# A change to a kernel

A Trainium2 kernel in raw Bass. Each change is traced through the code before it is run; then its result is given, and at the end why.

## The inputs

From the reference program:

~~~python
kernel_name = 'mk_adj_preln_d4_adj_r2_cad9c5'
~~~

The reference program's inputs, by name, type and shape:

~~~text
x: float32 [16, 512, 128]
adj: float32 [512, 512]
L0_gnn_W1: float32 [128, 128]
L0_gnn_b1: float32 [128]
L0_gnn_W2: float32 [128, 128]
L0_gnn_b2: float32 [128]
L1_gnn_Wg0: float32 [128, 128]
L1_gnn_bg0: float32 [128]
L1_gnn_Wg1: float32 [128, 128]
L1_gnn_bg1: float32 [128]
L1_gnn_Wih: float32 [4, 512, 128]
L1_gnn_Whh: float32 [4, 512, 128]
L1_gnn_bih: float32 [4, 512]
L1_gnn_bhh: float32 [4, 512]
L2_gnn_W1: float32 [256, 128]
L2_gnn_b1: float32 [256]
L2_gnn_g1: float32 [256]
L2_gnn_be1: float32 [256]
L2_gnn_W2: float32 [128, 256]
L2_gnn_b2: float32 [128]
L2_gnn_g2: float32 [128]
L2_gnn_be2: float32 [128]
L3_gnn_Wqkv: float32 [128, 384]
L3_gnn_Wo: float32 [128, 128]
~~~

## The kernel

This version passes the check below. Parts that the changes do not touch are left out, as marked.

~~~python
from contextlib import ExitStack, contextmanager
import concourse.bass as bass
from concourse import mybir
F32=mybir.dt.float32
BF16=mybir.dt.bfloat16
ALU=mybir.AluOpType
ACT=mybir.ActivationFunctionType
AX=mybir.AxisListType
P=128
N=512
NT=N//P
class Steps:
    def __init__(self, sem, base=0):
        self.sem, self.base, self.n = sem, base, 0
    def inc(self, ins):
        self.n += 1
        ins.then_inc(self.sem, 1)
# ... lines 18 to 21 left out
def constants(nc, sem, ident, ones, below, sub):
    filled=sem("filled"); shaped=sem("shaped")
    with nc.Block() as block:
        @block.gpsimd
        def _(pool):
# ... lines 27 to 31 left out
            nc.gpsimd.affine_select(out=sub[:],in_=sub[:],compare_op=ALU.is_equal,fill=0.0,base=-1,pattern=[[P,NT],[-1,N]],channel_multiplier=1).then_inc(shaped,1)
# ... lines 33 to 35 left out
        sb1=lambda n,s: c.enter_context(nc.sbuf_tensor(n,s,F32))
# ... lines 37 to 108 left out
PANEL=8
DELTA=1e-12
TINY=1e-30
def panel_block(p): return PANEL*p//P
def panel_lag(p): return (5,4,4,3)[panel_block(p)]
def update_from(p): return (1,1,2,2)[panel_block(p)]
def version(m):
    v=0
    while PANEL*(v+1)+panel_lag(v)<=m: v+=1
    return v
def slot(m):
    return PANEL-1-m%PANEL if m//PANEL%2==0 else PANEL+m%PANEL
def pending(m):
    s=[slot(q) for q in range(max(1,PANEL*version(m)),m)]
    return (min(s),max(s)+1) if s else None
def copies_of(v):
    return sum(NT-panel_block(p) for p in range(v))
def update_tile(m):
    p=m//PANEL-1
    if p<0: return None
    t=panel_block(p)+m%PANEL-update_from(p)
    return (p,t) if m%PANEL>=update_from(p) and t<NT else None
def ends_panel(m): return m>=PANEL and m%PANEL==0
def regime(m):
# ... lines 133 to 145 stand in the diff
    return (NT-1,copies_of(p)) if b+m%PANEL-update_from(p)<NT-1 else (b,copies_of(p)+1)
def tridiagonalise(nc, sem, psum, ident, ones, below, sub, A0, A1_, V, tau, esub):
    with ExitStack() as c:
# ... lines 149 to 155 stand in the diff
        gta=sb1("pairs_rows",[P,N]); gtb=sb1("pairs_rows_neg",[P,N])
        x_ready=sem("x_ready"); turned_ready=sem("pairs_turned_ready"); nrm_ready=sem("norm_part_ready"); gp_ready=sem("pair_parts_ready"); h_ready=sem("sign_ready"); sh_ready=sem("signed_unit_ready"); xm_ready=sem("x_below_ready"); u_ready=sem("beta_ready"); y_ready=sem("y_ready"); c_ready=sem("A_col_ready"); dp_ready=sem("dot_parts_ready"); kap_ready=sem("kappa_ready"); pc_ready=sem("p_col_ready"); w_ready=sem("w_ready"); ds=sem("dve_step"); e_ready=sem("unit_col_ready")
        xrow_ps=sem("xrow_ps"); s2_ps=sem("s2_ps"); sel_ps=sem("rows_ps"); g_ps=sem("pair_dots_ps"); Ax_ps=sem("Ax_ps"); r_ready=sem("inverse_norm_ready"); dot_ps=sem("u_dots_ps"); master=sem("A_in_psum"); gt_ps=sem("pairs_rows_ps"); up_ps=sem("A_updated_ps"); rest_ps=sem("rest_ps")
        root=sem("root"); t2_ready=sem("twice_norm_ready"); s_ready=sem("shift_ready"); ub_ready=sem("bu_ready"); ubh_ready=sem("half_bu_ready"); kept=sem("refl_kept"); gt_copied=sem("pairs_rows_copied"); A_copied=sem("A_copied"); squares=sem("rest_squares")
        MA=psum[0:4]; XR,GT=psum[4:6]
        LAST=N-1; PANELS=N//PANEL; TAIL=(NT-1)*P
        NORM=psum[6]; ROWS=psum[7][:,ROW0-2:ROW0+2+2*SLOTS]
        swapped=lambda a: a.rearrange("p (s e) -> p s e",e=2)[:,:,::-1]
        in_pairs=lambda a: a.rearrange("p (s e) -> p s e",e=2)
# ... lines 165 to 171 stand in the diff
        with nc.Block() as block:
            @block.tensor
            def _(pe):
                pe.wait_ge(x_ready,1)
                for t in range(NT):
                    nc.tensor.matmul(MA[t][:],ident[:],A0[:,t,:],start=True,stop=True).then_inc(master,1)
                def streamed(m, count):
                    t,copies=still_tile(m)
                    if count and copies: pe.wait_ge(A_copied,copies)
                    for _ in range(count):
                        nc.tensor.matmul(psum[t][:],still[:,0:P],still[:],start=False,stop=True,skip_group_check=True)
                def transposed(p):
                    pe.wait_ge(turned_ready,p+1)
                    if p<P//PANEL: pe.wait_ge(y_ready,PANEL*(p+1))
                    for t in range(panel_block(p),NT):
                        ins=nc.tensor.transpose(GT[0:32+SLOTS,t*P:(t+1)*P],turned[:,t,:],ident[:])
                    ins.then_inc(gt_ps,1)
                def updated(p, t):
                    c0=PANEL*p
                    pe.wait_ge(gt_copied,2*p+2)
                    pe.wait_ge(A_copied,copies_of(p))
                    nc.tensor.matmul(MA[t][:,c0:N],gta[:,t*P:(t+1)*P],gtb[:,c0:N],start=False,stop=True,skip_group_check=True).then_inc(up_ps,1)
                def pivot(m): return ident[:,m%P:m%P+1].broadcast_to([P,P])
                def row_selected(m, t):
# ... lines 196 to 218 stand in the diff
                    if r<3:
                        if r==2: product(m,NT-1)
                        else:
                            for t in range(b,NT):
# ... lines 223 to 237 stand in the diff
                        else:
                            pe.wait_ge(y_ready,m)
# ... lines 240 to 260 stand in the diff
                updated(p,NT-1)
                for t in range(NT):
                    pe.wait_ge(squares,t+1)
                    ins=nc.tensor.matmul(XR[:],ones[:],dsub[:,t,:],start=t==0,stop=t==NT-1)
                ins.then_inc(rest_ps,1)
            @block.scalar
            def _(act):
                def pairs_turned(p):
                    lo=G_+SLOTS*(p%2); sl=slice(panel_block(p),NT)
                    act.wait_ge(w_ready,PANEL*(p+1)-1); act.wait_ge(ub_ready,PANEL*(p+1)-1)
                    nc.scalar.copy(turned[:,sl,0:SLOTS],XG[:,sl,lo:lo+SLOTS])
                    nc.scalar.activation(turned[:,sl,32:32+SLOTS].rearrange("p t (s e) -> p t s e",e=2),XG[:,sl,lo:lo+SLOTS].rearrange("p t (s e) -> p t s e",e=2)[:,:,:,::-1],ACT.Copy,scale=-1.0).then_inc(turned_ready,1)
                def rows_copied(p):
                    c0=panel_block(p)*P
                    act.wait_ge(gt_ps,p+1)
                    nc.scalar.copy(gta[0:SLOTS,c0:N],GT[0:SLOTS,c0:N]).then_inc(gt_copied,1)
                    nc.scalar.copy(gtb[0:SLOTS,c0:N],GT[32:32+SLOTS,c0:N]).then_inc(gt_copied,1)
                def tile_copied(p, t):
                    c0=PANEL*(p-p%2)
                    act.wait_ge(up_ps,copies_of(p)+(t-panel_block(p)+1))
                    nc.scalar.copy(A[(p+1)%2][:,t,c0:N],MA[t][:,c0:N]).then_inc(A_copied,1)
                def reflector_kept(q):
                    nc.scalar.copy(tau[:,q-1:q],s[:,q%2,T0:T0+1]).then_inc(kept,1)
                    nc.scalar.copy(esub[:,q-1:q],s[:,q%2,S_:S_+1]).then_inc(kept,1)
                for m in range(1,N):
                    i=m-1; b=m//P; sl=slice(b,NT); u=m%2; U_=G_+2*slot(m); wide=b<NT-1; r=regime(m)
# ... lines 287 to 293 stand in the diff
                    ins=nc.scalar.activation(xm[:,b:b+1],XG[:,b,X_:X_+1],ACT.Copy,scale=below[:,b,i:i+1])
                    if wide: ins=nc.scalar.copy(xm[:,b+1:NT],XG[:,b+1:NT,X_])
                    ins.then_inc(xm_ready,1)
                    if r==0:
                        act.wait_ge(r_ready,m)
                        nc.scalar.activation(s[:,u,T2:T2+1],norm2(m),ACT.Identity,scale=s[:,u,R:R+1],bias=s[:,u,Y:Y+1]).then_inc(t2_ready,1)
# ... lines 300 to 312 stand in the diff
                        ins.then_inc(pc_ready,1)
                    act.wait_ge(u_ready,m)
# ... lines 315 to 321 stand in the diff
                act.wait_ge(A_copied,copies_of(PANELS)); act.wait_ge(kept,2*LAST)
            @block.vector
            def _(v):
                k=Steps(ds)
                def link(ins):
                    k.inc(ins); v.wait_ge(ds,k.at())
                k.inc(nc.vector.memset(XG[:],0.0)); k.inc(nc.vector.memset(tiny[:],TINY)); k.inc(nc.vector.memset(turned[:],0.0)); k.inc(nc.vector.memset(gp[:],0.0)); k.inc(nc.vector.memset(gta[:],0.0)); k.inc(nc.vector.memset(gtb[:],0.0)); k.inc(nc.vector.memset(still[:],0.0))
                for b_ in (V[:],tau[:,N-1:N],esub[:,N-1:N]): k.inc(nc.vector.memset(b_,0.0))
                link(nc.vector.tensor_scalar(dsub[:],sub[:],DELTA,None,ALU.mult))
                link(nc.vector.tensor_tensor(xt[:],sub[:,:,0],below[:,:,0],ALU.add))
                link(nc.vector.tensor_tensor(xt[:],A0[:,:,0],xt[:],ALU.mult))
                nc.vector.tensor_tensor(XG[:,:,X_],xt[:],dsub[:,:,0],ALU.add).then_inc(x_ready,1)
                v.wait_ge(x_ready,1)
                row_at=[0]
                def close(q):
                    w=q%2; sl=slice(q//P,NT); early=TAIL<=q+1<N
                    col=lambda j: s[:,w,j:j+1]
                    w_at=G_+2*slot(q)+1
                    v.wait_ge(ubh_ready,q); v.wait_ge(pc_ready,q)
                    if q==LAST: v.wait_ge(dot_ps,q)
                    nc.vector.scalar_tensor_tensor(out=col(KAP),in0=col(S_),scalar=dots(q)[:,1:2],in1=dots(q)[:,0:1],op0=ALU.mult,op1=ALU.add).then_inc(kap_ready,1)
                    v.wait_ge(kap_ready,q)
                    if early:
                        k.inc(nc.vector.tensor_scalar(col(KAPH),col(KAP),-0.5,None,ALU.mult)); half_at=k.at()
                        v.wait_ge(sel_ps,q+1)
                    nc.vector.scalar_tensor_tensor(out=XG[:,sl,w_at],in0=ubh[:,sl],scalar=col(KAP),in1=XG[:,sl,PC_],op0=ALU.mult,op1=ALU.add).then_inc(w_ready,1)
                    if early:
                        v.wait_ge(ds,half_at)
                        at=4+2*slot(q)
                        k.inc(nc.vector.scalar_tensor_tensor(out=ROWS[:,at:at+1],in0=col(KAPH),scalar=ROWS[:,at+1:at+2],in1=ROWS[:,3:4],op0=ALU.mult,op1=ALU.add)); row_at[0]=k.at()
                def step(m):
                    i=m-1; b=m//P; sl=slice(b,NT); NB=NT-b; u=m%2; a=A[version(m)%2]; L=pending(m); wide=b<NT-1; tiles=pe_tiles(m); r=regime(m)
                    col=lambda j: s[:,u,j:j+1]
                    x,y,cc=XG[:,sl,X_],XG[:,sl,Y_],XG[:,sl,C_]
                    ALPHA=ROWS[:,1:2] if wide else NORM[:,0:1]
                    n2=2*(L[1]-L[0]) if L else 0
                    own=[t for t in range(b,NT) if t not in tiles]
                    pairs=lambda: XG[:,sl,G_+2*L[0]:G_+2*L[1]]
                    longs=list(own) if wide else []
                    done={}
                    def mark(name, ins):
                        k.inc(ins); done[name]=k.at()
                    def after(name):
                        v.wait_ge(ds,done[name])
                    def multiply(count):
                        for _ in range(min(count,len(longs))):
                            t=longs.pop(0)
                            mark("Ax",nc.vector.tensor_tensor_reduce(out=junk[:,t,m:N],in0=XR[:,m:N],in1=a[:,t,m:N],scale=1.0,scalar=0.0,op0=ALU.mult,op1=ALU.add,accum_out=px[:,t:t+1]))
                    def pair_parts():
                        if not L: return
                        v.wait_ge(ub_ready,m-1); v.wait_ge(w_ready,m-1)
                        link(nc.vector.tensor_tensor(prod[:,sl,0:n2],pairs(),x.unsqueeze(2).broadcast_to([P,NB,n2]),ALU.mult))
                        nc.vector.tensor_reduce(gp[:,2+2*L[0]:2+2*L[1]],prod[:,sl,0:n2].rearrange("p t k -> p k t"),AX.X,ALU.add).then_inc(gp_ready,1)
                    def inverse():
                        v.wait_ge(root,m)
                        ins=nc.vector.reciprocal(col(R),col(Y))
                        if r==0: ins.then_inc(r_ready,1)
                        else: mark("R",ins)
                    def sign():
                        if wide: v.wait_ge(sel_ps,m)
                        if wide and L: v.wait_ge(g_ps,m-1)
                        nc.vector.tensor_scalar(col(H),ALPHA,0.0,0.5,ALU.is_ge,ALU.subtract).then_inc(h_ready,1)
                    def twice_norm():
                        after("R")
                        nc.vector.scalar_tensor_tensor(out=col(T2),in0=col(R),scalar=norm2(m),in1=col(Y),op0=ALU.mult,op1=ALU.add).then_inc(t2_ready,1)
                    def shift():
                        v.wait_ge(t2_ready,m); v.wait_ge(h_ready,m)
                        mark("S",nc.vector.tensor_tensor(col(S_),col(T2),col(H),ALU.mult))
                    def by_both():
                        if not L: return
                        v.wait_ge(g_ps,m-1)
                        both=psum[7][:,0:2*ROW0].rearrange("p (q c) -> p q c",c=ROW0)[:,:,2+2*L[0]:2+2*L[1]]
                        mark("cp",nc.vector.tensor_tensor(cprod[:,:,sl,0:n2],pairs().unsqueeze(1).broadcast_to([P,2,NB,n2]),both.unsqueeze(2).broadcast_to([P,2,NB,n2]),ALU.mult))
                    def by_dots():
                        v.wait_ge(g_ps,m-1)
                        mark("cp",nc.vector.tensor_tensor(cprod[:,0,sl,0:n2],pairs(),pair_dots(m)[:,2+2*L[0]:2+2*L[1]].unsqueeze(1).broadcast_to([P,NB,n2]),ALU.mult))
                    def by_rows():
                        if wide: v.wait_ge(sel_ps,m)
                        k.inc(nc.vector.tensor_tensor(cprod[:,1,sl,0:n2],pairs(),ROWS[:,4+2*L[0]:4+2*L[1]].unsqueeze(1).broadcast_to([P,NB,n2]),ALU.mult))
                    def corrections():
# ... lines 402 to 411 stand in the diff
                        k.inc(nc.vector.scalar_tensor_tensor(out=V[:,sl,i],in0=sub[:,sl,i],scalar=col(S_),in1=x,op0=ALU.mult,op1=ALU.add))
                    def less(out, in0, t, q):
                        if L: return nc.vector.tensor_tensor(out,in0,cor[:,q,t],ALU.subtract)
                        return nc.vector.tensor_copy(out,in0)
# ... lines 416 to 425 stand in the diff
                        v.wait_ge(y_ready,m)
                        k.inc(nc.vector.tensor_tensor_reduce(out=sq[:,0,sl],in0=V[:,sl,i],in1=y,scale=1.0,scalar=0.0,op0=ALU.mult,op1=ALU.add,accum_out=dp[:,0:1]))
                        nc.vector.tensor_tensor_reduce(out=sq[:,1,sl],in0=V[:,sl,i],in1=cc,scale=1.0,scalar=0.0,op0=ALU.mult,op1=ALU.add,accum_out=dp[:,1:2]).then_inc(dp_ready,1)
                    def denominator():
                        if r>0: after("S")
                        mark("N2",nc.vector.scalar_tensor_tensor(out=col(N2_),in0=col(S_),scalar=ALPHA,in1=col(S_),op0=ALU.add,op1=ALU.mult))
                    def inverses():
                        after("N2")
                        nc.vector.reciprocal(s[:,u,T0:T0+2],s[:,u,N2_:N2_+2]).then_inc(u_ready,1)
                    def p_column():
                        v.wait_ge(y_ready,m)
                        nc.vector.scalar_tensor_tensor(out=XG[:,sl,PC_],in0=cc,scalar=col(S_),in1=y,op0=ALU.mult,op1=ALU.add).then_inc(pc_ready,1)
                    def y_below():
                        v.wait_ge(y_ready,m)
                        mark("ym",nc.vector.tensor_tensor(ym[:,sl],y,below[:,sl,i],ALU.mult))
                    def x_by_shift():
                        v.wait_ge(xm_ready,m); v.wait_ge(u_ready,m)
                        mark("xq",nc.vector.tensor_tensor(xq[:,sl],xm[:,sl],col(Q).broadcast_to([P,NB]),ALU.mult))
                    def x_scaled():
                        after("xq")
                        mark("xt",nc.vector.tensor_tensor(xt[:,sl],xq[:,sl],col(T0).broadcast_to([P,NB]),ALU.mult))
                    def y_scaled():
# ... lines 448 to 477 stand in the diff
                    step(m)
                close(LAST)
                v.wait_ge(A_copied,copies_of(PANELS)); v.wait_ge(kept,2*LAST); v.wait_ge(ds,k.at())
                v.sem_clear(ds); k.n=0
                rest=junk[:,0]
                for t in range(NT):
                    link(nc.vector.tensor_tensor(dsub[:,t],below[:,t],V[:,t],ALU.mult))
                    nc.vector.tensor_tensor(dsub[:,t],dsub[:,t],dsub[:,t],ALU.mult).then_inc(squares,1)
                v.wait_ge(rest_ps,1)
# ... lines 487 to 493 left out
        sb1=lambda n,s: c.enter_context(nc.sbuf_tensor(n,s,F32))
# ... lines 495 to 538 left out
BLK=8
# ... lines 540 to 548 left out
def eigenvalues(nc, sem, psum, ident, neg_d, neg_e2, bound, k_index, lam, V, tau):
    with ExitStack() as c:
        sb1=lambda n,s: c.enter_context(nc.sbuf_tensor(n,s,F32))
# ... lines 552 to 560 left out
        BLOCKS=N//2//BLK
# ... lines 562 to 567 left out
        with nc.Block() as block:
# ... lines 569 to 574 left out
            def _(pe):
                def less_d(h):
                    xd=XD[h%4]
                    rows=neg_d[:].rearrange("p (a u) -> p a u",u=BLK)[:,h:2*BLOCKS-h:2*BLOCKS-1-2*h,:]
                    nc.tensor.matmul(xd.rearrange("p (d u) k -> p d u k",d=2),ident[:],rows.unsqueeze(3).broadcast_to([P,2,BLK,GRID]),start=True,stop=False)
                def plus_x(h):
                    nc.tensor.matmul(XD[h%4],ident[:],pts[:].unsqueeze(1).broadcast_to([P,2*BLK,GRID]),start=False,stop=True).then_inc(xd_ready,1)
# ... lines 582 to 608 left out
                def sweep(s):
# ... lines 610 to 614 left out
                    for h in range(BLOCKS):
# ... lines 616 to 618 left out
                        nc.tensor.matmul(PAIR[h%2][:],ident_b[:],sign[:,h%2,0:BLK*G2],start=False,stop=True).then_inc(paired,1)
# ... lines 620 to 636 left out
            def _(act):
                def factor(i):
                    act.wait_ge(factor_ps,i+1)
                    q,part=divmod(i-1,3)
                    if i==0:
                        nc.scalar.copy(tcol[:,0],F[:,0:NT]).then_inc(tcol_sb,1)
                        nc.scalar.activation(tcol[:,1],F[:,0:NT],ACT.Copy,scale=-1.0).then_inc(factor_sb,1)
# ... lines 644 to 656 left out
                def sweep(s):
# ... lines 658 to 661 left out
                    for h in range(BLOCKS):
                        act.wait_ge(ready,s*BLOCKS+(h+1))
                        if h>=2: act.wait_ge(paired,s*BLOCKS+(h-1))
                        nc.scalar.activation(sign[:,h%2],poly[:,h%2].rearrange("p u k -> p (u k)"),ACT.Sign,bias=bias[:,0:1]).then_inc(signed,1)
# ... lines 666 to 671 left out
                for g in range(NT-1):
                    if g: act.wait_ge(gsum,g)
                    nc.scalar.activation(kept_rows[:],crow[:],ACT.Sign,bias=k_half[:,g:g+1],scale=-1.0,accum_out=gacc[:,g:g+1]).then_inc(gsum,1)
# ... lines 675 to 905 left out
        sb1=lambda n,s: c.enter_context(nc.sbuf_tensor(n,s,F32))
# ... lines 907 to 1015 left out
def vectors_from_factors(nc, sem, psum, ident, d, e, lam, lane, cut, ecut, Z, Zt):
    with ExitStack() as c:
        sb1=lambda n,s: c.enter_context(nc.sbuf_tensor(n,s,F32))
# ... lines 1019 to 1022 left out
        step=sem("vec2_step"); io=sem("vec2_iota"); bc=sem("lam_bc"); sq=sem("norm2_ready"); rt=sem("norm_root"); zt_ready=sem("zt_ready"); zp=sem("z_ps"); hot_ready=sem("twist_ready"); hot_copied=sem("twist_copied"); swept=sem("lane_swept"); cut_swept=sem("cut_swept")
        sc=lambda j: s4[:,j,:]
        MN,MXP,NRM,Y,R,INV,ZL,RHO,VU,VAL,ACTV,REM,SGN,T0,T1=range(15)
        with nc.Block() as block:
# ... lines 1027 to 1040 left out
            def _(act):
# ... lines 1042 to 1050 left out
                act.wait_ge(sq,1)
# ... lines 1052 to 1058 left out
            def _(v):
# ... lines 1060 to 1112 left out
                nc.vector.tensor_reduce(sc(NRM),lane[0][:],AX.X,ALU.add).then_inc(sq,1)
                v.wait_ge(sq,1); v.wait_ge(rt,1)
# ... lines 1115 to 1158 left out
def back_transform(nc, sem, psum, ident, V, TT, U, UT, prm, w, raw):
    with ExitStack() as c:
        sb1=lambda n,s: c.enter_context(nc.sbuf_tensor(n,s,F32))
# ... lines 1162 to 1216 left out
def symmetric_eigenvectors(nc, sem, psum, ident, ones, prm, adj, adjT, deg, U, UT, wih, whh, keep, until_arranged):
    with ExitStack() as c:
# ... lines 1219 to 1221 left out
        A=UT; V=wih[:].rearrange("p g k -> p (g k)").rearrange("p (t n) -> p t n",n=N)
# ... lines 1223 to 1228 left out
        constants(nc,sem,ident,ones,below,sub)
        laplacian(nc,sem,psum,ident,prm["adj"],adj,adjT,deg,A)
        tridiagonalise(nc,sem,psum,ident,ones,below,sub,A,U,V,tau,esub)
# ... lines 1232 to 1234 left out
        diagonal_rows(nc,sem,psum,ident,A,esub,d,e,neg_d,neg_e2,bound,eigen_index)
        eigenvalues(nc,sem,psum,ident,neg_d,neg_e2,bound,eigen_index,lam,V,tau)
# ... lines 1237 to 1239 left out
        back_transform(nc,sem,psum,ident,V,tau,U,UT,prm,w,raw)
# ... lines 1241 to 1274 left out
def arrange_parameters(nc, sem, psum, ident, w, raw):
        rows,lw,w1,w2=raw["rows"],raw["lw"],raw["w1"],raw["w2"]
        tp=sem("param_ps"); ev=sem("param_done")
        with nc.Block() as block:
            @block.tensor
            def _(pe):
# ... lines 1281 to 1285 left out
                nc.tensor.transpose(psum[0][:,0:NROWS],rows[:],ident[0:NROWS,0:NROWS]).then_inc(tp,1)
# ... lines 1287 to 1307 left out
ROWS={"L1_gnn_bih":(0,16),"L1_gnn_bhh":(16,16),"L0_gnn_b1":(32,1),"L2_gnn_b1":(33,2),"L2_gnn_g1":(35,2),"L2_gnn_be1":(37,2),"L2_gnn_b2":(39,1),"L2_gnn_g2":(40,1),"L2_gnn_be2":(41,1),"L1_gnn_bg0":(42,1)}
NROWS=43
NLOADS=NT+len(ROWS)+4+6+2
def layernorm_relu(nc, sem, tag, X, H):
    with ExitStack() as c:
        sb1=lambda n,s: c.enter_context(nc.sbuf_tensor(n+tag,s,F32))
# ... lines 1314 to 1317 left out
        with nc.Block() as block:
            @block.vector
            def _(v):
# ... lines 1321 to 1354 left out
                nc.vector.tensor_scalar(H[:,t],H[:,t],0.0,None,ALU.max).then_inc(last,1)
                v.wait_ge(last,1)
            @block.scalar
            def _(act):
# ... lines 1359 to 1361 left out
                def normalise(t, lo, hi):
                    act.wait_ge(co,t+1)
                    for b in range(lo,hi):
                        nc.scalar.activation(H[:,t,b,:],X[:,t,b,:],ACT.Relu,bias=st[:,NB,t,b:b+1],scale=st[:,RS,t,b:b+1]).then_inc(ou,1)
# ... lines 1366 to 1372 left out
def graph_layers(nc, sem, psum, X, H, U, UT, adj, adjT, deg, w, ones, ident, AhT, bias1, HT):
# ... lines 1374 to 1377 left out
    with ExitStack() as c:
        sb1=lambda n,s: c.enter_context(nc.sbuf_tensor(n,s,F32))
# ... lines 1380 to 1382 left out
        both=lambda n: (sem(n+"_spectral"),sem(n+"_gcn"))
        agg_ps=both("agg_ps"); agg_sb=both("agg_sb"); hid_ps=both("hid_ps"); hid_sb=both("hid_sb"); out_ps=both("out_ps"); out_sb=both("out_sb"); y_ps=both("y_ps"); y_sb=both("y_sb")
        hid_biased=sem("hid_biased"); stats=(sem("ln_stats_0"),sem("ln_stats_1")); step=sem("ln_step"); var_ready=(sem("ln_var_0"),sem("ln_var_1")); root=(sem("ln_root_0"),sem("ln_root_1")); coef=(sem("ln_coef_0"),sem("ln_coef_1")); h_ready=(sem("h_ready_0"),sem("h_ready_1"))
        gm=sem("gm_step"); rowsum_ready=sem("gm_rowsum_ready"); rowsum_ps=sem("gm_rowsum_ps"); bias_ready=sem("gm_bias_ready"); deg_ready=sem("gm_deg_ready"); deg_root=sem("gm_deg_root"); dis_ready=sem("gm_dis_ready"); dis_ps=sem("gm_dis_ps"); row_copied=sem("gm_row_copied")
        AGG,HID,OUT,Y=psum[0:2],psum[2:4],psum[4:6],psum[6:8]
        with nc.Block() as block:
            @block.tensor
            def _(pe):
                def layer(L, g, M1, Wa, Wb, finish):
                    g4=g*GROUP
                    for s,u in order(3):
                        b=g4+u
                        if s==0:
                            pe.wait_ge(h_ready[L],(b+1)*NT)
                            if b>=2: pe.wait_ge(agg_sb[L],b-1)
                            elif L==GC: pe.wait_ge(agg_sb[SP_],B)
# ... lines 1399 to 1401 left out
                        if s==1:
                            pe.wait_ge(agg_sb[L],b+1)
                            if b>=2: pe.wait_ge(hid_biased if L==GC else hid_sb[L],b-1)
                            elif L==GC: pe.wait_ge(hid_sb[SP_],B)
# ... lines 1406 to 1414 left out
                    for j in range(NT):
                        if g4+j>=2: pe.wait_ge(y_sb[L],g4+j-1)
                        elif L==GC: pe.wait_ge(y_sb[SP_],B)
# ... lines 1418 to 1438 left out
            def _(act):
# ... lines 1440 to 1442 left out
                def normalise(n, g, u):
                    if u==0: act.wait_ge(coef[n],g+1)
                    if n==1 and u==0: act.wait_ge(agg_ps[SP_],(g+1)*GROUP)
                    for t in range(NT):
                        nc.scalar.activation(H[:,t,g*GROUP+u,:],X[:,t,g*GROUP+u,:],ACT.Relu,bias=st[:,n,NB,t,u:u+1],scale=st[:,n,RS,t,u:u+1]).then_inc(h_ready[n],1)
                def aggregated(L, b):
# ... lines 1449 to 1451 left out
                    elif L==GC: act.wait_ge(hid_ps[SP_],B)
                    nc.scalar.copy(ag[:,u%2],AGG[u%2][:]).then_inc(agg_sb[L],1)
                def hidden(L, b):
                    u=b%GROUP
                    if b>=2: act.wait_ge(out_ps[L],b-1)
                    elif L==GC: act.wait_ge(out_ps[SP_],B)
# ... lines 1458 to 1490 left out
            def _(v):
# ... lines 1492 to 1498 left out
                def variance(n, g):
# ... lines 1500 to 1502 left out
                    if g: v.wait_ge(h_ready[n],g*GROUP*NT)
# ... lines 1504 to 1519 left out
                def second(L, b, b2):
# ... lines 1521 to 1523 left out
                    elif u==0 and L==GC: v.wait_ge(y_ps[SP_],B)
                    nc.vector.tensor_tensor(os[:,:,u,:],OUT[u%2][:].rearrange("p (t d) -> p t d",t=NT),b2[:].unsqueeze(1).broadcast_to([P,NT,D]),ALU.add).then_inc(out_sb[L],1)
# ... lines 1526 to 1580 left out
def recurrent_layer(nc, sem, psum, HT, WihT, WhhT, gate_bias):
    I,F_,G,O=range(4)
# ... lines 1583 to 1602 left out
    with ExitStack() as c:
        sb1=lambda n,s: c.enter_context(nc.sbuf_tensor(n,s,F32))
# ... lines 1605 to 1608 left out
        bank=lambda p,u,g: psum[4*u+g][:,0:width(p)]
# ... lines 1610 to 1612 left out
        with nc.Block() as block:
# ... lines 1614 to 1623 left out
            def _(pe):
                for n,(p,j,s,u) in enumerate(steps):
                    if n>=2: pe.wait_ge(gates_sb,n-1)
                    if p>=SPREAD_FROM: pe.wait_ge(phased,by_phase.index((p,2*j+u,s))+1)
                    elif s==0 and outs_needed(p,2*j+u): pe.wait_ge(outd,outs_needed(p,2*j+u))
# ... lines 1629 to 1637 left out
            def _(act):
                def tail(n):
                    p,j,s,u=steps[n]; w=width(p)
                    act.wait_ge(cell,n+1)
                    nc.scalar.activation(th[:,u,0:w],C[:,u,0:w],ACT.Tanh,scale=0.5).then_inc(tc,1)
# ... lines 1643 to 1681 left out
def add_transposed(nc, sem, tag, psum, ident, HT, X, scale=None, bias=None):
    with ExitStack() as c:
        sb1=lambda n,s: c.enter_context(nc.sbuf_tensor(n+tag,s,F32))
        q=sb1("ht_in",[P,2,N])
        stg=sem("ht_staged"+tag); tp=sem("ht_ps"+tag); ad=sem("ht_added"+tag)
        with nc.Block() as block:
            @block.scalar
            def _(act):
                with act.Fori(0,B//2) as j:
                    for u in range(2):
                        act.wait_ge(tp,j*2)
                        src=HT[:,bass.ds(j*2+u,1),:].rearrange("p o n -> p (o n)")
                        if scale is None: nc.scalar.copy(q[:,u],src).then_inc(stg,1)
                        else: nc.scalar.activation(q[:,u],src,ACT.Identity,bias=bias,scale=scale).then_inc(stg,1)
# ... lines 1696 to 1711 left out
def batchnorm_layers(nc, sem, psum, ident, HT, H, HQ, AhT, W1T, W2T, cols, X):
    with ExitStack() as c:
        sb1=lambda n,s: c.enter_context(nc.sbuf_tensor(n,s,F32))
# ... lines 1715 to 1742 left out
        with ExitStack() as c2:
# ... lines 1744 to 1746 left out
            tps=sem("bn0_turned_ps"); added=sem("bn0_added"); stats=sem("bn0_ln_stats"); step=sem("bn0_ln_step"); var_ready=sem("bn0_ln_var"); root=sem("bn0_ln_root"); coef=sem("bn0_ln_coef"); h_ready=sem("bn0_h_ready")
# ... lines 1748 to 1752 left out
            with nc.Block() as block:
                @block.tensor
                def _(pe):
# ... lines 1756 to 1766 left out
                    for b in range(B):
                        pe.wait_ge(h_ready,(b+1)*NT)
# ... lines 1769 to 1776 left out
                def _(act):
# ... lines 1778 to 1780 left out
                    def normalise(b):
                        g,u=divmod(b,GROUP)
                        act.wait_ge(coef,g+1)
                        for t in range(NT):
                            nc.scalar.activation(H[:,t,b,:],X[:,t,b,:],ACT.Relu,bias=ls[:,g%2,NB,t,u:u+1],scale=ls[:,g%2,RS_,t,u:u+1]).then_inc(h_ready,1)
# ... lines 1786 to 1803 left out
                def _(v):
# ... lines 1805 to 1815 left out
                    def variance(g):
# ... lines 1817 to 1819 left out
                        if g>=2: v.wait_ge(h_ready,(g-1)*GROUP*NT)
# ... lines 1821 to 1851 left out
        with ExitStack() as c2:
            r=c2.enter_context(nc.sbuf_tensor("bn_relu",[P,2,2,N],F32))
            rel=sem("bn2_relu"); ops=sem("bn2_ps"); osb=sem("bn2_sb"); sts=sem("bn2_stats")
            with nc.Block() as block:
                @block.scalar
                def _(act):
                    for j in range(0,B//2):
                        for u in range(2):
                            act.wait_ge(ops,j*2)
                            for f in range(2):
                                nc.scalar.activation(r[:,u,f],Pm[f][:,j*2+u,:],ACT.Relu,bias=bia[:,f:f+1],scale=scl[:,f:f+1]).then_inc(rel,1)
# ... lines 1863 to 1871 left out
                def _(v):
                    for j in range(0,B//2):
                        for u in range(2):
                            v.wait_ge(ops,j*2+(u+1))
                            nc.vector.tensor_scalar(HQ[:,bass.ds(j*2+u,1),:].rearrange("p o n -> p (o n)"),psum[u][:],cols[:,39:40],None,ALU.add).then_inc(osb,1)
                        for u in range(2):
                            v.wait_ge(osb,j*2+(u+1))
                            nc.vector.bn_stats(st2[:,bass.ds(j*2+u,1),:].rearrange("p o n -> p (o n)"),HQ[:,bass.ds(j*2+u,1),:].rearrange("p o n -> p (o n)")).then_inc(sts,1)
                    v.wait_ge(sts,B)
        coefficients("2",2,3,[st2[:]])
        add_transposed(nc,sem,"_bn",psum,ident,HQ,X,scale=scl[:,2:3],bias=bia[:,2:3])
def attention(nc, sem, psum, ident, adj, H, Wqkv, Wo, X, out):
    with ExitStack() as c:
        sb1=lambda n,s: c.enter_context(nc.sbuf_tensor(n,s,F32))
# ... lines 1886 to 1889 left out
        S={n:sem("att_"+n) for n in names}
# ... lines 1891 to 1896 left out
        with nc.Block() as block:
# ... lines 1898 to 1901 left out
            def _(pe):
# ... lines 1903 to 1907 left out
                def project(b):
                    pe.wait_ge(S["hT_sb"],b+1)
                    nc.tensor.matmul(psum[1][:],Wqk[:],hT[:,b%2],start=True,stop=True).then_inc(S["g_ps"],1)
# ... lines 1911 to 1951 left out
            def _(act):
# ... lines 1953 to 1957 left out
                for n in range(TILES+2):
                    b,t=divmod(n,NT)
                    if n<TILES:
                        act.wait_ge(S["least"],n+1)
                        if n>=3: act.wait_ge(S["pT_ps"],n-2)
                        nc.scalar.activation(pr[:,n%3,0:w(t)],masked[:,n%3,0:w(t)],ACT.Exp,bias=least[:,b,t:t+1],scale=-1.0,accum_out=total[:,b,t:t+1]).then_inc(S["probs"],1)
# ... lines 1964 to 1970 left out
            def _(v):
                def projections(b):
                    v.wait_ge(S["g_ps"],b+1)
# ... lines 1974 to 2017 left out
def build(nc, args, out):
    with ExitStack() as c:
        sb=lambda n,s: c.enter_context(nc.sbuf_tensor(n,s,F32))
        psum=[c.enter_context(nc.psum_tensor(f"ps{i}",[P,512],F32)) for i in range(8)]
# ... lines 2022 to 2033 left out
        with ExitStack() as c2:
            HT=c2.enter_context(nc.sbuf_tensor("h_features",[P,B,N],F32))
            graph_layers(nc,sem,psum,X,H,U,UT,adj,adjT,deg,w,ones,ident,AhT,bias1,HT)
            recurrent_layer(nc,sem,psum,HT,w["WihT"],w["WhhT"],w["gate_bias"])
            parts.close(); sem=parts.enter_context(semaphores(nc))
            batchnorm_layers(nc,sem,psum,ident,HT,H,HTf,AhT,w["L2W1T"],w["L2W2T"],cols,X)
        layernorm_relu(nc,sem,"_3",X,H)
        attention(nc,sem,psum,ident,adj,H,w["L3_gnn_Wqkv"],w["L3_gnn_Wo"],X,out)
# ... lines 2042 to 2057 left out
~~~

## The check

Each version is built for the chip and then run in the instruction-level simulator with its race detector on. The run must end, and the outputs must be finite and agree with the reference within bounds. A version can fail by a data race, a semaphore race, a deadlock, NaN or inf, wrong values, a read of memory that it has not written, or a refusal by the build. The simulator fills memory that was never written with NaN and refuses most reads of bytes that still belong to an earlier tile.

## Change 1, to the kernel above

~~~diff
--- before.py
+++ after.py
@@ -133,13 +133,13 @@
     return min(m//P,3)
 def first_of_panel(m): return m>PANEL and m%PANEL==1
 def pe_tiles(m):
-    alone=regime(m)==3 or regime(m)<2 and (update_tile(m) or first_of_panel(m))
-    return range(NT-1 if alone else NT-2,NT)
+    return range(NT-1 if regime(m)==3 else NT-2,NT)
 def streams(m):
-    kind=3 if first_of_panel(m) else 2 if ends_panel(m) else 1 if update_tile(m) else 0
-    return (((0,1,2),(0,1,2),(0,1,2),(2,1,2)),((0,1,2),(0,1,2),(0,1,2),(2,1,2)),((0,2,2),(0,1,2),(0,2,2),(0,1,2)),((0,0,0),)*4)[regime(m)][kind]
+    if regime(m)==3: return (2 if update_tile(m) else 3,2)
+    return (1 if update_tile(m) or ends_panel(m) else 2,2)
 def still_tile(m):
     p=m//PANEL-1
+    if regime(m)==3: return (NT,0)
     if m>=2*P+PANEL: return (1,copies_of(2*P//PANEL))
     if p<0: return (NT-1,0)
     b=panel_block(p)
@@ -149,7 +149,7 @@
         sb1=lambda n,s: c.enter_context(nc.sbuf_tensor(n,s,F32))
         SLOTS=2*PANEL; Y_,C_,E_,X_,Z_,PC_,D_,G_=range(8); CW=G_+2*SLOTS; ROW0=64
         XG=sb1("vectors",[P,NT,CW]); prod=sb1("pair_products",[P,NT,2*SLOTS]); gp=sb1("norm_and_pair_parts",[P,2+2*SLOTS]); cprod=sb1("correction_products",[P,2,NT,2*SLOTS]); cor=sb1("correction",[P,2,NT])
-        sq=sb1("small_products",[P,3,NT]); dp=sb1("dot_parts",[P,2]); px=sb1("A_x_col",[P,NT]); xm=sb1("x_below",[P,NT]); ym=sb1("y_below",[P,NT]); xq=sb1("x_by_shift",[P,NT]); xt=sb1("x_scaled",[P,NT]); yq=sb1("y_scaled",[P,NT]); ubh=sb1("half_bu",[P,NT]); sh=sb1("signed_unit",[P,NT])
+        sq=sb1("small_products",[P,3,NT]); dp=sb1("dot_parts",[P,2]); px=sb1("A_x_col",[P,NT]); xm=sb1("x_below",[P,NT]); ym=sb1("y_below",[P,NT]); xq=sb1("x_by_shift",[P,NT]); xt=sb1("x_scaled",[P,NT]); yq=sb1("y_scaled",[P,NT]); ubh=sb1("half_bu",[P,NT]); sh=sb1("signed_unit",[P,1])
         junk=sb1("products",[P,NT,N]); s=sb1("refl",[P,2,10]); tiny=sb1("tiny",[P,1]); dsub=sb1("delta_sub",[P,NT,N])
         still=c.enter_context(nc.sbuf_tensor("zero_stream",[P,N],BF16))
         turned=sb1("pairs_and_turned",[P,NT,32+SLOTS])
@@ -165,7 +165,7 @@
         def pair_dots(m): return psum[(7,7,7,1)[regime(m)]][:,0:2+2*SLOTS]
         def dots(m): return NORM[:,2:4] if m<TAIL else psum[0][:,0:2]
         WIDE=P
-        def ax(m): return psum[0][:,2:3] if m>=TAIL else psum[5 if m<P+PANEL else 0][:,0:2*WIDE]
+        def ax(m): return psum[0][:,WIDE:2*WIDE] if m>=TAIL else psum[5 if m<P+PANEL else 0][:,0:2*WIDE]
         def norm2(m): return NORM[:,1:2] if m>=TAIL else NORM[:,0:1]
         A=(A0,A1_)
         Y,R,H,T2,N2_,S_,T0,Q,KAP,KAPH=range(10)
@@ -196,23 +196,27 @@
                     n=4+2*pending(m)[1] if pending(m) else 4
                     lo=PC_-X_ if m>=TAIL else 0
                     nc.tensor.matmul(in_pairs(ROWS[:,lo:n]),pivot(m),swapped(XG[:,t,X_+lo:X_+n]),start=True,stop=True).then_inc(sel_ps,1)
-                def product(m, j):
-                    b=m//P; tiles=pe_tiles(m)
-                    if j not in tiles: return
+                def product(m, j, rows=None):
+                    b=m//P; o=(j-pe_tiles(m)[0])*WIDE
                     pe.wait_ge(A_copied,copies_of(version(m)))
                     if PANEL<m<P+PANEL: pe.wait_ge(gt_copied,2*((m-1)//PANEL))
-                    w=WIDE if m<TAIL else 1; o=(j-tiles[0])*w
-                    for t in range(NT-1,b-1,-1):
-                        ins=nc.tensor.matmul(ax(m)[:,o:o+w],A[version(m)%2][:,t,j*P:(j+1)*P],XG[:,t,X_:X_+1].broadcast_to([P,w]),start=t==NT-1,stop=t==b)
-                    if j==tiles[0]: ins.then_inc(Ax_ps,1)
+                    for t in range(NT-1,b-1,-1) if rows is None else rows:
+                        ins=nc.tensor.matmul(ax(m)[:,o:o+WIDE],A[version(m)%2][:,t,j*P:(j+1)*P],XG[:,t,X_:X_+1].broadcast_to([P,WIDE]),start=t==NT-1,stop=t==b)
+                    if j==pe_tiles(m)[0] and t==b: ins.then_inc(Ax_ps,1)
                 def norm(m):
-                    pe.wait_ge(nrm_ready,m); pe.wait_ge(kap_ready,m-1)
+                    pe.wait_ge(nrm_ready,m)
+                    if m>1: pe.wait_ge(kap_ready,m-1)
                     nc.tensor.matmul(norm2(m),ones[:],gp[:,0:1],start=True,stop=True).then_inc(s2_ps,1)
                 def pair_sums(m):
                     L=pending(m)
                     if not L: return
                     pe.wait_ge(gp_ready,m-1)
                     nc.tensor.matmul(in_pairs(pair_dots(m)[:,2+2*L[0]:2+2*L[1]]),ones[:],swapped(gp[:,2+2*L[0]:2+2*L[1]]),start=True,stop=True).then_inc(g_ps,1)
+                def pair_products(m):
+                    L=pending(m); b=m//P
+                    for t in range(b,NT):
+                        ins=nc.tensor.matmul(in_pairs(pair_dots(m)[:,2+2*L[0]:2+2*L[1]]),XG[:,t,X_:X_+1].broadcast_to([P,P]),swapped(XG[:,t,G_+2*L[0]:G_+2*L[1]]),start=t==b,stop=t==NT-1)
+                    ins.then_inc(g_ps,1)
                 for m in range(1,N):
                     b=m//P; L=pending(m); tiles=pe_tiles(m); r=regime(m)
                     pe.wait_ge(x_ready,m)
@@ -223,15 +227,17 @@
                                 ins=nc.tensor.transpose(XR[:,t*P:(t+1)*P],XG[:,t,X_:X_+1].broadcast_to([P,P]),ident[:])
                             ins.then_inc(xrow_ps,1)
                         norm(m)
+                        if r==0: product(m,NT-1)
                         if m>1: pe.wait_ge(ub_ready,m-1); pe.wait_ge(w_ready,m-1)
+                        if r==2: pair_products(m)
                         row_selected(m,b)
-                        streamed(m,streams(m)[0])
-                        if r<2: product(m,NT-1)
-                        pair_sums(m)
+                        if r==0: pair_sums(m)
+                        if r==1:
+                            product(m,NT-1,range(NT-1,b,-1)); pair_sums(m); product(m,NT-1,range(b,b+1))
                         product(m,NT-2)
                         if ends_panel(m): transposed(m//PANEL-1)
                         if update_tile(m): updated(*update_tile(m))
-                        streamed(m,streams(m)[1])
+                        streamed(m,streams(m)[0])
                         if r<2:
                             pe.wait_ge(dp_ready,m)
                             nc.tensor.matmul(dots(m),ones[:],dp[:],start=True,stop=True).then_inc(dot_ps,1)
@@ -240,21 +246,22 @@
                             for t in range(b,NT):
                                 ins=nc.tensor.matmul(dots(m),V[:,t,m-1:m].broadcast_to([P,P]),XG[:,t,Y_:Y_+2],start=t==b,stop=t==NT-1)
                             ins.then_inc(dot_ps,1)
-                        streamed(m,streams(m)[2])
                     else:
-                        xx=XG[:,NT-1,X_:X_+1].broadcast_to([P,P])
-                        pe.wait_ge(e_ready,m-TAIL+1); pe.wait_ge(kap_ready,m-1)
-                        nc.tensor.matmul(NORM[:,0:2],xx,XG[:,NT-1,E_:X_+1],start=True,stop=True).then_inc(s2_ps,1)
+                        pe.wait_ge(e_ready,m-TAIL+1)
+                        if m==TAIL: pe.wait_ge(kap_ready,m-1)
+                        nc.tensor.matmul(NORM[:,0:2],XG[:,NT-1,X_:X_+1].broadcast_to([P,P]),XG[:,NT-1,E_:X_+1],start=True,stop=True).then_inc(s2_ps,1)
                         pe.wait_ge(ub_ready,m-1); pe.wait_ge(w_ready,m-1)
-                        nc.tensor.matmul(in_pairs(pair_dots(m)[:,2+2*L[0]:2+2*L[1]]),xx,swapped(XG[:,NT-1,G_+2*L[0]:G_+2*L[1]]),start=True,stop=True).then_inc(g_ps,1)
+                        pair_products(m)
                         product(m,NT-1)
                         if ends_panel(m): transposed(m//PANEL-1)
                         if update_tile(m): updated(*update_tile(m))
+                        streamed(m,streams(m)[0])
                         pe.wait_ge(y_ready,m)
                         nc.tensor.matmul(dots(m),V[:,NT-1,m-1:m].broadcast_to([P,P]),XG[:,NT-1,Y_:Y_+2],start=True,stop=True).then_inc(dot_ps,1)
                     if TAIL<=m+1<N:
                         pe.wait_ge(ub_ready,m); pe.wait_ge(pc_ready,m)
                         row_selected(m+1,NT-1)
+                    streamed(m,streams(m)[1])
                 p=PANELS-1
                 pe.wait_ge(w_ready,LAST); pe.wait_ge(ub_ready,LAST)
                 transposed(p)
@@ -287,7 +294,6 @@
                     act.wait_ge(x_ready,m)
                     if wide: nc.scalar.activation(sq[:,2,sl],XG[:,sl,X_],ACT.Square,accum_out=gp[:,0:1]).then_inc(nrm_ready,1)
                     if ends_panel(m): pairs_turned(m//PANEL-1)
-                    if first_of_panel(m) and r==0: rows_copied(m//PANEL-1)
                     act.wait_ge(s2_ps,m)
                     nc.scalar.activation(s[:,u,Y:Y+1],norm2(m),ACT.Sqrt,bias=tiny[:,0:1]).then_inc(root,1)
                     if TAIL<=m+1<N: nc.scalar.copy(XG[:,NT-1,E_:E_+1],ident[:,(m+1)%P:(m+1)%P+1]).then_inc(e_ready,1)
@@ -300,13 +306,8 @@
                     if r==0:
                         act.wait_ge(t2_ready,m); act.wait_ge(h_ready,m)
                         nc.scalar.activation(s[:,u,S_:S_+1],s[:,u,T2:T2+1],ACT.Copy,scale=s[:,u,H:H+1]).then_inc(s_ready,1)
-                    if r==2:
-                        act.wait_ge(h_ready,m)
-                        nc.scalar.activation(sh[:,sl],sub[:,sl,i],ACT.Copy,scale=s[:,u,H:H+1]).then_inc(sh_ready,1)
                     if m>1: reflector_kept(m-1)
-                    if first_of_panel(m) and P<=m<TAIL+PANEL: rows_copied(m//PANEL-1)
-                    if update_tile(m): tile_copied(*update_tile(m))
-                    if r>=2:
+                    if r==3:
                         act.wait_ge(y_ready,m)
                         for t in range(b,NT):
                             ins=nc.scalar.activation(XG[:,t,PC_:PC_+1],XG[:,t,C_:C_+1],ACT.Identity,scale=s[:,u,S_:S_+1],bias=XG[:,t,Y_:Y_+1])
@@ -315,7 +316,8 @@
                     if wide: nc.scalar.activation(XG[:,sl,U_],V[:,sl,i],ACT.Copy,scale=s[:,u,T0:T0+1]).then_inc(ub_ready,1)
                     act.wait_ge(ub_ready,m)
                     nc.scalar.activation(ubh[:,sl],XG[:,sl,U_],ACT.Copy,scale=-0.5).then_inc(ubh_ready,1)
-                    if m>TAIL and m%PANEL==0: rows_copied(m//PANEL-1)
+                    if update_tile(m): tile_copied(*update_tile(m))
+                    if ends_panel(m): rows_copied(m//PANEL-1)
                 reflector_kept(LAST)
                 p=PANELS-1
                 pairs_turned(p); rows_copied(p); tile_copied(p,NT-1)
@@ -402,10 +404,13 @@
                         if not L: return
                         after("cp")
                         mark("cor",nc.vector.tensor_reduce(cor[:,:,sl],cprod[:,:,sl,0:n2],AX.X,ALU.add))
+                    def signed_unit():
+                        v.wait_ge(h_ready,m)
+                        nc.vector.tensor_scalar(sh[:],sub[:,b,i:i+1],col(H),None,ALU.mult).then_inc(sh_ready,1)
                     def reflector():
-                        if r==2:
-                            v.wait_ge(sh_ready,m-2*P+1); v.wait_ge(t2_ready,m)
-                            k.inc(nc.vector.scalar_tensor_tensor(out=V[:,sl,i],in0=sh[:,sl],scalar=col(T2),in1=x,op0=ALU.mult,op1=ALU.add))
+                        if r==3:
+                            v.wait_ge(sh_ready,m-TAIL+1); v.wait_ge(t2_ready,m)
+                            k.inc(nc.vector.scalar_tensor_tensor(out=V[:,sl,i],in0=sh[:],scalar=col(T2),in1=x,op0=ALU.mult,op1=ALU.add))
                             return
                         if r==0: v.wait_ge(s_ready,m)
                         else: after("S")
@@ -416,10 +421,11 @@
                     def column_of_A():
                         if L: after("cor")
                         less(cc,a[:,sl,m],sl,1).then_inc(c_ready,1)
-                    def matrix_times_x():
-                        if wide and own:
+                    def first_rows_of_y():
+                        if own:
                             after("Ax")
                             k.inc(less(XG[:,b:tiles[0],Y_],px[:,b:tiles[0]],slice(b,tiles[0]),0))
+                    def last_rows_of_y():
                         v.wait_ge(Ax_ps,m)
                         less(XG[:,tiles[0]:NT,Y_],ax(m)[:,0:(len(tiles)-1)*WIDE+1:WIDE],slice(tiles[0],NT),0).then_inc(y_ready,1)
                     def dot_parts():
@@ -448,30 +454,27 @@
                         after("ym")
                         mark("yq",nc.vector.scalar_tensor_tensor(out=yq[:,sl],in0=ym[:,sl],scalar=col(Q),in1=dsub[:,sl,m],op0=ALU.mult,op1=ALU.subtract))
                     if m>1: close(m-1)
-                    if wide:
+                    if r<2:
                         pair_parts()
-                        v.wait_ge(A_copied,copies_of(version(m)))
-                        if r<2: v.wait_ge(xrow_ps,m)
-                        if r==0:
-                            multiply(1); inverse(); multiply(1); sign(); multiply(1)
-                            by_both(); corrections(); reflector(); column_of_A(); matrix_times_x(); denominator(); dot_parts(); inverses(); y_below(); p_column()
-                        elif r==1:
-                            multiply(1); inverse(); twice_norm(); multiply(1); sign(); shift(); by_both(); corrections()
-                            reflector(); column_of_A(); matrix_times_x(); denominator(); dot_parts(); inverses(); y_below(); p_column()
-                        else:
-                            inverse(); sign(); twice_norm(); by_both(); shift(); corrections(); reflector()
-                            column_of_A(); denominator(); matrix_times_x(); inverses(); y_below()
-                        x_by_shift(); y_scaled(); x_scaled()
+                        v.wait_ge(A_copied,copies_of(version(m))); v.wait_ge(xrow_ps,m)
+                    if r==0:
+                        multiply(1); inverse(); multiply(1); sign(); by_both(); corrections(); reflector(); column_of_A()
+                        first_rows_of_y(); denominator(); inverses(); x_by_shift(); x_scaled(); last_rows_of_y(); dot_parts(); y_below(); y_scaled(); p_column()
+                    elif r==1:
+                        multiply(1); inverse(); twice_norm(); by_both(); sign(); shift(); corrections(); reflector(); column_of_A()
+                        first_rows_of_y(); denominator(); inverses(); x_by_shift(); x_scaled(); last_rows_of_y(); dot_parts(); y_below(); y_scaled(); p_column()
+                    elif r==2:
+                        inverse(); twice_norm(); by_both(); sign(); shift(); corrections(); reflector(); v.wait_ge(A_copied,copies_of(version(m))); column_of_A()
+                        last_rows_of_y(); denominator(); inverses(); x_by_shift(); x_scaled(); y_below(); y_scaled(); p_column()
                     else:
                         v.wait_ge(ds,row_at[0])
-                        by_rows(); inverse(); sign(); twice_norm(); by_dots(); shift(); corrections()
-                        reflector(); denominator(); column_of_A(); matrix_times_x()
-                        inverses(); y_below()
+                        by_rows(); inverse(); sign(); twice_norm(); signed_unit(); by_dots(); reflector(); shift(); corrections()
+                        denominator(); column_of_A(); last_rows_of_y(); inverses(); y_below()
                         v.wait_ge(u_ready,m)
                         nc.vector.tensor_scalar(XG[:,sl,G_+2*slot(m)],V[:,sl,i],col(T0),None,ALU.mult).then_inc(ub_ready,1)
                         x_by_shift(); y_scaled(); x_scaled()
                     if m<LAST:
-                        v.wait_ge(dot_ps,m); after("xt")
+                        v.wait_ge(dot_ps,m); after("xt"); after("yq")
                         nc.vector.scalar_tensor_tensor(out=XG[:,sl,X_],in0=xt[:,sl],scalar=dots(m)[:,0:1],in1=yq[:,sl],op0=ALU.mult,op1=ALU.subtract).then_inc(x_ready,1)
                 for m in range(1,N):
                     if m%64==0: v.wait_ge(ds,k.at()); v.sem_clear(ds); k.n=0
~~~

### Trace

1. Hunks, in diff order.
- `pe_tiles` becomes tiles 2,3 for every step with m<384. `streams` returns two counts. `still_tile` returns `(NT,0)`, which is psum[4], in regime 3.
- `sh` shrinks from [P,NT] to [P,1].
- `ax(m)` for m>=384 becomes psum[0][:,128:256].
- PE helpers: `product` takes a `rows` range; `norm` and the regime 3 branch drop some `kap_ready` waits; the new `pair_products` writes `pair_dots` and increments `g_ps`.
- PE loop: regime 0 does `product` early, regime 1 splits it around `pair_sums`, and regime 2 runs `pair_products` before `row_selected`. Streams move.
- ACT: `rows_copied` and `tile_copied` move to the end of a step; the regime 2 `sh` and PC work goes away.
- DVE: new `signed_unit`, `matrix_times_x` is split in two, and the call order is new in all four regimes; `after("yq")` is added before the x update.

2. Regimes. `regime(m)` is `min(m//P,3)`, so regime 0 is m=1..127, regime 1 is 128..255, regime 2 is 256..383 and regime 3 is 384..511.

3. Can `product` overwrite GT (psum[5]) while transposed rows still lie there? At m=8, `transposed(0)` waits `y_ready,8`, so DVE has read `ax(8)`. ACT copies the rows at the end of its step 8. At m=9 `product` waits `gt_copied` 2*(8//8)=2, which is both copies. At m=128, p=15 is below 16, so the y wait applies. From m=136 `ax` is psum[0] and the GT conflict is gone.

4. Is psum[0] free at m=136? Panel 15 starts at column 120, in block 0. `version(136)`: panel 15 needs 8*16+5=133<=136, so version is 16 and `product` waits `copies_of(16)`, which covers the tile 0 copy. Panels from 16 on update only tiles 1..3.

5. Do late tile copies starve or race a stream? In panel 0, tiles 0..3 are updated at m=9..12 and copied at the ends of ACT steps 9..12. At m=9..11, 0+m%8-1 is below 3, so streams go to psum[3], whose update comes at 12. At m=12 they go to tile 0 after `copies_of(0)+1`=1 copy, the one from step 9. In block 1, step %8=3 gives tile 3, and streams use tile 1, copied at %8=1. For m>=264 the target is psum[1] after `copies_of(32)`. In regime 3 it is psum[4], which has no reader until `rest_ps`. No conflict appears, and each awaited copy comes from an earlier ACT step.

6. Regime 0 on DVE: `sign()` comes before `by_both()`, and `sign` has `if wide: v.wait_ge(sel_ps,m)`. So the row half of psum[7] is ordered before its read. Operands for `x_by_shift` and `x_scaled` come after `u_ready` and `after("xq")`; `dot_parts` waits `y_ready`.

7. Regime 1 on DVE now has `by_both(); sign();`. `by_both` waits only `g_ps,m-1`, yet reads `both=psum[7][:,0:2*ROW0]` split at c=64. With q=0 this is the pair dots; with q=1 it covers columns 66+2*L[0] to 66+2*L[1], which are ROWS columns 4+2*L[0] on, since ROWS starts at 62. Does `g_ps` cover the rows? In regime 1 the PE does `row_selected(m,b)` first and `pair_sums(m)` later. The Trainium skill's TensorE page says matmuls start and complete in program order, so the `g_ps` increment comes after the row matmul. This closes for m=128..255. The split `product` group leaves an accumulation open in psum[5] or psum[0], a different bank from psum[7], so nothing clears its bits.

8. Regime 2, m=256. PE order: `product(m,NT-1)`, `norm(m)`, waits `ub_ready`,255 and `w_ready`,255, then `if r==2: pair_products(m)`, then `row_selected(m,b)`. `pair_products` does t=2 (start) and t=3 (stop) into psum[7] and increments `g_ps` on t=3, taking it to 255. Only after that does `row_selected` issue its start=True matmul into `ROWS[:,0:n]`, psum[7] columns from 62, which increments `sel_ps` to 256.

9. DVE at m=256: `inverse(); twice_norm(); by_both(); sign();`. Is `sel_ps>=256` awaited before `by_both`?
- `close(255)`: `early` requires TAIL<=256, false, so its `sel_ps` wait is skipped.
- `inverse` waits `root,256`, which ACT gives after `s2_ps` from `norm`, before `row_selected` on PE.
- `twice_norm` waits its own "R".
- `by_both` waits `g_ps,255`, satisfied by `pair_products`, one matmul too early.
- The `sel_ps` wait stands in `sign()`, called next.
So nothing orders the row matmul's write with the `both` read.

10. Do the bytes meet? version(256): panel 30 needs 8*31+4=252<=256, panel 31 needs 260>256, so version is 31. `pending(256)` covers q=248..255. 248//8=31 is odd, so the slots are 8..15 and L=(8,16). `both` with q=1 reads columns 64+18 to 64+34, i.e. 82..97. `row_selected` has n=4+32=36 and writes 62..97. The reads lie inside the written range, in one bank and over all 128 partitions. The PSUM page adds that a TensorE write and a VectorE read of one bank and quadrant together raise a collision, so even the q=0 half (columns 18..33) conflicts with the in-flight row matmul. Before the change `sign()` stood ahead of `by_both()` in regime 2.

11. Regime 3, briefly. `by_rows` is covered through `row_at` and the `sel_ps` wait in `close`. `by_dots` uses psum[1] after `g_ps`. Dropping `kap_ready` for m>384 leaves NORM's old readers behind `x_ready`, since DVE passes `after("N2")` before the x update. psum[0]'s `dots(m-1)` is read by kappa before `w_ready,m-1`, which PE awaits before `product`. `sh` is [P,1], matching NB=1, written by `signed_unit` and awaited by `sh_ready,m-TAIL+1`. These hold.

12. Forecast: regimes 0 and 1 run clean. At m=256 the DVE product in `by_both` reads the selected rows in psum[7] with only `g_ps` behind it, while `row_selected` follows that increment. No printed line orders the two, so the race detector should report it on any schedule. Stale rows giving wrong values would be the later symptom, so the data race ranks first.

Verdict before the run: it fails with a data race (chance of passing: 4 in 100).

### Result

The version failed with a data race.

~~~text
PsumBankConflict: PSUM bank conflict (core 0): DVE READ(ps7) and the earlier PE WRITE(ps7) both use PSUM bank 7, partitions 0-31, and nothing orders them: the earlier instruction is PE instruction #4823 and engine DVE is only synchronized with PE instructions through #4822.
Prior Instruction I-8464 :  PE Matmult out=[dt.float32@ps7_set+62:[[512, 128], [1, 36]]] in=[dt.float32@vectors_set+82:[[156, 128], [2, 18], [-1, 2]], dt.float32@ident_set:[[128, 128], [0, 128]]] start_tensor_calc=True stop_tensor_calc=True tile_size=(128, 128) tile_position=(0, 0)  update:S[rows_ps]++1
Current Instruction I-35472 : DVE TensorTensor wait:S[pair_dots_ps]>=255 out=[dt.float32@correction_products_set+64:[[256, 128], [128, 2], [32, 2], [1, 16]]] in=[dt.float32@vectors_set+101:[[156, 128], [0, 2], [39, 2], [1, 16]], dt.float32@ps7_set+18:[[512, 128], [64, 2], [0, 2], [1, 16]]] op=AluOpType.mult  update:S[dve_step]++1
~~~

## Why change 1 failed

Another version passed the same check. Against the failing version:

~~~diff
--- before.py
+++ after.py
@@ -380,8 +380,7 @@
                         if r==0: ins.then_inc(r_ready,1)
                         else: mark("R",ins)
                     def sign():
-                        if wide: v.wait_ge(sel_ps,m)
-                        if wide and L: v.wait_ge(g_ps,m-1)
+                        if wide: v.wait_ge(*(g_ps,m-1) if L and r<2 else (sel_ps,m))
                         nc.vector.tensor_scalar(col(H),ALPHA,0.0,0.5,ALU.is_ge,ALU.subtract).then_inc(h_ready,1)
                     def twice_norm():
                         after("R")
@@ -391,7 +390,7 @@
                         mark("S",nc.vector.tensor_tensor(col(S_),col(T2),col(H),ALU.mult))
                     def by_both():
                         if not L: return
-                        v.wait_ge(g_ps,m-1)
+                        v.wait_ge(*(sel_ps,m) if r==2 else (g_ps,m-1))
                         both=psum[7][:,0:2*ROW0].rearrange("p (q c) -> p q c",c=ROW0)[:,:,2+2*L[0]:2+2*L[1]]
                         mark("cp",nc.vector.tensor_tensor(cprod[:,:,sl,0:n2],pairs().unsqueeze(1).broadcast_to([P,2,NB,n2]),both.unsqueeze(2).broadcast_to([P,2,NB,n2]),ALU.mult))
                     def by_dots():
@@ -474,7 +473,7 @@
                         nc.vector.tensor_scalar(XG[:,sl,G_+2*slot(m)],V[:,sl,i],col(T0),None,ALU.mult).then_inc(ub_ready,1)
                         x_by_shift(); y_scaled(); x_scaled()
                     if m<LAST:
-                        v.wait_ge(dot_ps,m); after("xt"); after("yq")
+                        v.wait_ge(dot_ps,m); v.wait_ge(ds,max(done["xt"],done["yq"]))
                         nc.vector.scalar_tensor_tensor(out=XG[:,sl,X_],in0=xt[:,sl],scalar=dots(m)[:,0:1],in1=yq[:,sl],op0=ALU.mult,op1=ALU.subtract).then_inc(x_ready,1)
                 for m in range(1,N):
                     if m%64==0: v.wait_ge(ds,k.at()); v.sem_clear(ds); k.n=0
~~~

At m=256 the PE, after `product` and `norm`, runs `pair_products(m)` ahead of `row_selected(m,b)`. Its t=3 matmul raises `g_ps` to 255 and is, by the count, #4822. Then `row_selected(m,b)` writes 36 columns of bank 7 from column 62 as #4823, raising `sel_ps` to 256.

The changed DVE order for regime 2 is `inverse(); twice_norm(); by_both(); sign();`. `by_both` waits only `v.wait_ge(g_ps,m-1)` and reads both halves of psum[7], columns 18..33 and 82..97. The `sel_ps` wait sits in `sign()`, one call later, so nothing orders #4823 before the read. Previously either wait covered the row write in regime 2: `pair_sums(m)` followed `row_selected(m,b)` on the PE, so `g_ps` came after it, and `sign()` with its `sel_ps` wait came before `by_both()`. The change undid both.

The rule is the message's: two engines on one bank, unordered. The PSUM page agrees.

The repair line is `v.wait_ge(*(sel_ps,m) if r==2 else (g_ps,m-1))` in `by_both`. Matmuls complete in program order, so `sel_ps` also covers the pair products: a cure. The new `sign()` wait only drops waits that are implied: in regimes 0 and 1 `pair_sums` follows `row_selected`, and in regime 2 `row_selected` follows `pair_products`.

A chip would be exposed too (not run): the PSUM page has such an overlap raise `PSUM_COLLISION` and mostly return wrong data, and columns 82..97 could be read before they are written.

The trace in hindsight. Steps 8 to 10 decided it: `g_ps` reaches 255 on the matmul just before the row write, and `by_both` waits on nothing else. The message matches in detail: wait value 255, PSUM columns from 18 with step 64, 16 wide, and a 36-column write from 62. Recounting version(256)=31, slots 8..15 and L=(8,16) gives the same addresses. Step 7's closing of regime 1 is consistent with the passing version, which keeps `g_ps` as the only wait there. No second fault was named; steps 3, 5 and 11 closed their doubts on printed lines, and the passing version leaves those lines alone.

To carry over. When a consumer is moved ahead of a call that held a semaphore wait, or a producer's matmuls swap order, list every part of the PSUM bank it reads and check that its own wait, or an earlier wait on its engine, covers the last matmul into that bank.
